# A change to a kernel

A Trainium2 kernel in raw Bass. Each change is traced through the code before it is run; then its result is given, and at the end why.

## The inputs

The reference program's inputs, by name, type and shape:

~~~text
L0_attn_hidden_states: float32 [1, 1024, 512]
L0_attn_Wq: float32 [4096, 512]
L0_attn_bq: float32 [4096]
L0_attn_Wk: float32 [1024, 512]
L0_attn_bk: float32 [1024]
L0_attn_Wv: float32 [1024, 512]
L0_attn_bv: float32 [1024]
L0_attn_Wo: float32 [512, 4096]
L0_attn_M: float32 [8, 128, 128]
L0_attn_z: float32 [8, 128]
L0_ffn_ln_w: float32 [512]
L0_ffn_gate_w: float32 [1792, 512]
L0_ffn_up_w: float32 [1792, 512]
L0_ffn_down_w: float32 [512, 1792]
L1_attn_Wqkv: float32 [512, 544]
L1_attn_Wo: float32 [512, 512]
L1_ffn_base_W: float32 [512, 512]
L1_ffn_gate_W: float32 [28, 512]
L1_ffn_lora_A: float32 [28, 8, 512]
L1_ffn_lora_B: float32 [28, 512, 8]
~~~

## The kernel

This version passes the check below. Parts that the changes do not touch are left out, as marked.

~~~python
from contextlib import ExitStack
import numpy as np
import concourse.bass as bass
from concourse import mybir
F32 = mybir.dt.float32
F32R = mybir.dt.float32r
BF16 = mybir.dt.bfloat16
U32 = mybir.dt.uint32
ALU = mybir.AluOpType
ACT = mybir.ActivationFunctionType
X = mybir.AxisListType.X
P = 128
S = 1024
HID = 512
NT = S // P
KC = HID // P
BANK = 512
LN_EPS = 1e-5
H0, D0, G0 = 8, 128, 4
DEN_EPS = 1e-6
INNER = 1792
NJ = INNER // P
RMS_EPS = 1e-5
HALF = 4
WCH = 2 * KC * P + HID
GW, UW, DW = 0, KC * P, 2 * KC * P
RAW_BUFS = 3
WO_BUFS = 4
HEADS_AT = (0, 2, 5, 8)
WBUFS = 3
H1, D1 = 32, 16
PAIRS = H1 // 2
SCALE = float(D1) ** -0.5
STK = 64
BIAS_ROWS = 6
QHI, QLO = BIAS_ROWS, BIAS_ROWS + 2 * D1
VW = 32
S1_BUFS, S2_BUFS, P_BUFS = 3, 2, 12
LEAD = 2
EARLY_FROM = 3
NE, RANK, SCALING = 28, 8, 2.0
ER = NE * RANK
LG = NE + ER
PHASES = 4
def split12(v):
    v = np.asarray(v, np.float32)
    hi = ((v.view(np.uint32) + np.uint32(0x800)) & np.uint32(0xFFFFF000)).view(np.float32)
    return hi, (v - hi).astype(np.float32)
def constants():
# ... lines 50 to 64 left out
    return {
# ... lines 66 to 70 left out
        "c_iota": np.tile(np.arange(NE, dtype=np.float32), (P, 1)),
    }
def score_pieces(t):
    kw = (t + 1) * P
# ... lines 75 to 86 left out
def attention_slots():
# ... lines 88 to 106 left out
    for last in left:
        slots[start[NT - 1] - LEAD][3][0].append(last)
    enter, busy, at = [], set(), 0
    for t in range(NT):
        at = max(at, (t + 1) * (t + 2) - 1 + 2)
        enter.append(at)
        busy |= set(range(at, at + 6))
        at += 6
    turn3 = []
    for t in range(NT):
        at = enter[t] + 8
        while at in busy:
            at += 1
        busy.add(at)
        turn3.append(at)
    for t in range(NT):
        slots[(t + 1) * (t + 2) + 1][4][0].append((t, "copy"))
        for step, after, place in (("turn0", 0, 4), ("norm0", 1, 2), ("turn1", 1, 4), ("norm1", 2, 2), ("turn2", 2, 4),
                                   ("high", 3, 1), ("low", 3, 3), ("project0", 4, 0), ("project1", 4, 1),
                                   ("project2", 4, 2), ("project3", 4, 3), ("stats", 5, 1), ("apply", 6, 0)):
            slots[enter[t] + after][4][place].append((t, step))
        for step, after, place in (("stats3", -1, 1), ("norm3", 0, 0), ("turn3", 0, 4), ("high3", 1, 1), ("low3", 1, 3)):
# ... lines 129 to 131 left out
def build(nc, A, out):
    ctx = ExitStack()
    with ctx:
        def sb(name, shape, dt=F32):
            return ctx.enter_context(nc.sbuf_tensor(name, shape, dt))
        def sem(name):
            return ctx.enter_context(nc.semaphore(name))
        def sems(name, n):
            return [sem(f"{name}{i}") for i in range(n)]
# ... lines 141 to 160 left out
        shift_t = sb("shift_t", [STK, 2, P], F32R)
# ... lines 162 to 173 left out
        def at(name, start, kb, shape, dt=F32):
            size = int(np.prod(shape[1:])) * mybir.dt.size(dt)
            assert start + int(kb * kib) + size <= b_at + room, (name, start + kb * kib + size - b_at - room)
            return nc.alloc_sbuf_tensor_at(name, shape, dt, offset=start + int(kb * kib))
# ... lines 178 to 186 left out
        m_raw = at("m_raw", c_at, 40, [P, H0, D0])
        m_hi = at("m_hi", c_at, 44, [P, H0, D0], F32R)
        m_lo = at("m_lo", c_at, 48, [P, H0, D0], F32R)
# ... lines 190 to 216 left out
        qt = at("qt", c_at, 0, [P, PAIRS, S], F32R)
        kt = at("kt", c_at, 64, [P, 2, S], F32R)
        ks = at("ks", c_at, 72, [P, 2, 2, STK], F32R)
# ... lines 220 to 230 left out
        at_hi, at_lo = nt_hi[:, 0], nt_lo[:, 0]
        delta3 = at("delta3", c_at, 110, [P, 2, HID])
        psum = ctx.enter_context(nc.psum_tensor("psum", [P, 8, BANK], F32))
        TR = [psum[:, b, :] for b in (6, 7, 6, 4)]
        Q0, SIGT, Y0 = psum[:, 0:2, :], psum[:, 2:4, :], [psum[:, 4, :], psum[:, 5, :]]
        GATE, UP, Y1 = psum[:, 0, :], psum[:, 1, :], psum[:, 2:6, :]
        QP, KVP, STKT = psum[:, 0, :], psum[:, 1, 0:2 * D1], [psum[:, 4, :], psum[:, 5, :]]
        S1 = [psum[:, b, :] for b in (2, 3, 7)]
        S2 = [psum[:, b, :] for b in range(4)]
        PV, BG = psum[:, 5:7, :], psum[:, 4, :]
        O3, L3 = [psum[:, b, :] for b in (0, 1, 5, 6)], [psum[:, 2, 0:LG], psum[:, 3, 0:LG]]
        HT = psum[:, 7, 0:2 * P]
        x_in = sems("x_in", NT)
        id_in, mask_in, bz_in, m_in, tab_in, lnw_in = map(sem, ("id_in", "mask_in", "bz_in", "m_in", "tab_in", "lnw_in"))
# ... lines 245 to 252 left out
        y_done, post_var, post_rstd, delta_ready, x_ready = (
            sems(n, PHASES) for n in ("y_done", "post_var", "post_rstd", "delta_ready", "x_ready"))
        dve_step, act_step, pool_step = sem("dve_step"), sem("act_step"), sem("pool_step")
        mask_ready, mhalf_ready = sem("mask_ready"), sem("mhalf_ready")
        wq_hi_ready, wq_ready, m_hi_ready, m_ready = map(sem, ("wq_hi_ready", "wq_ready", "m_hi_ready", "m_ready"))
# ... lines 258 to 268 left out
        qkv_done, q_hi_ready, k_hi_ready, v_ready, qs_ready, ks_ready, pads_ready, qs_bias = map(
            sem, ("qkv_done", "q_hi_ready", "k_hi_ready", "v_ready", "qs_ready", "ks_ready", "pads_ready", "qs_bias"))
        ktr_done, kt_ready, qtr_done, qt_act, qt_dve = map(sem, ("ktr_done", "kt_ready", "qtr_done", "qt_act", "qt_dve"))
        s1_done, s1_read, shift_ready, shift_t_ready = map(sem, ("s1_done", "s1_read", "shift_ready", "shift_t_ready"))
# ... lines 273 to 281 left out
        s1_base = [sum(len(pieces[u]) + 1 for u in range(t)) for t in range(NT)]
        batch_base = [t * (t + 1) for t in range(NT)]
        early = [(t, n) for t in range(2) for n in range(len(pieces[t]) + 1)]
        share = -(-len(early) // (NT - EARLY_FROM))
        early = [[] for t in range(EARLY_FROM)] + [early[i:i + share] for i in range(0, len(early), share)]
        early += [[] for t in range(NT + 1 - len(early))]
        last_use = 4 * batch_base[NT - 1]
        def s2_bank(use):
            return S2[use % (S2_BUFS if use < last_use else 4)]
        def cols(t):
            return slice(t * P, (t + 1) * P)
        def tile_transpose(p, t):
            if p in (1, 2):
                return mt_hi[:, :, cols(t)], mt_lo[:, :, cols(t)]
            if p == 3:
                return qt[:, 0:KC, cols(t)], qt[:, KC:2 * KC, cols(t)]
            return nt_hi[:, t % 2], nt_lo[:, t % 2]
        def delta_of(p, t):
            if p == 1 and t % HALF >= 2:
                return nx[:, 1, t % 2, :]
            return (delta3 if p == 3 else delta)[:, t % 2, :]
        def f32(ap):
            return ap.bitcast(F32)
        block = ctx.enter_context(nc.Block())
        @block.sync
        def _(sp):
# ... lines 308 to 314 left out
            sp.dma_start(x[:, 1, :], A["x"][0, P:2 * P, :]).then_inc(x_in[1], 16)
            sp.dma_start(m_raw[:], A["m"]).then_inc(m_in, 16)
            sp.dma_start(lnw[:], A["lnw"].broadcast_to([P, HID])).then_inc(lnw_in, 16)
            for h in range(H0):
                if h < NT - 2:
# ... lines 320 to 338 left out
            for t in range(NT):
# ... lines 340 to 346 left out
                if t == 1:
                    sp.wait_ge(qs_bias, 2 * NT)
                    sp.wait_ge(ktr_done, NT)
                    sp.dma_start(wo1_raw[:], A["wo1"]).then_inc(wo1_in, 16)
                if t == 2:
# ... lines 352 to 367 left out
        def _(dve):
            steps = [0]
            def link(ins):
                steps[0] += 1
                ins.then_inc(dve_step, 1)
                dve.wait_ge(dve_step, steps[0])
            def stats(kind, i, src, ready):
                link(dve.bn_stats(bn[:, kind, i, :], src))
                link(dve.bn_aggr(mv[:, kind, i, :], bn[:, kind, i, :]))
                v = mv[:, kind, i, 1:2]
                if kind == 0 and i // NT == 1:
                    ins = dve.tensor_scalar(ve[:, kind, i:i + 1], v, 1.0 + RMS_EPS, LN_EPS * RMS_EPS, ALU.mult, ALU.add)
                else:
                    ins = dve.tensor_scalar(ve[:, kind, i:i + 1], v, LN_EPS, None, ALU.add)
                ins.then_inc(ready, 1)
            def pre_stats(p, t):
                if p == 0:
                    dve.wait_ge(x_in[t], 16)
                else:
                    dve.wait_ge(x_ready[p - 1], t + 1)
                stats(0, p * NT + t, x[:, t, :], pre_var[p])
            def pre_norm(p, t):
                i = p * NT + t
                dve.wait_ge(pre_rstd[p], t + 1)
                if t >= 2:
                    dve.wait_ge(tr_done[p], t - 1)
                dve.tensor_scalar(nx[:, int(p == 1), t % 2, :], x[:, t, :], mv[:, 0, i, 0:1], rstd[:, 0, i:i + 1],
                                  ALU.subtract, ALU.mult).then_inc(nx_unscaled if p == 1 else nx_ready[p], 1)
            def pre_lo(p, t):
                hi, lo = tile_transpose(p, t)
                dve.wait_ge(nt_hi_ready[p], t + 1)
                dve.tensor_tensor(lo, TR[p].rearrange("p (k n) -> p k n", k=KC), f32(hi), ALU.subtract)\
                   .then_inc(nt_ready[p], 1)
            def post_stats(p, t, y):
                dve.wait_ge(y_done[p], t + 1 if p != 1 else t // HALF + 1)
                stats(1, p * NT + t, y, post_var[p])
            def wq_low(k):
                dve.wait_ge(wq_hi_ready, k + 1)
                dve.tensor_tensor(wq_lo[:, k, :], wq_raw[:, k, :], f32(wq_hi[:, k, :]), ALU.subtract)\
                   .then_inc(wq_ready, 1)
            def wo_sum(h):
                dve.wait_ge(wo0_in[h % WO_BUFS], 16 * (h // WO_BUFS + 1))
                if h >= 2:
                    dve.wait_ge(wsum_lo_ready, h - 1)
                dve.tensor_reduce(wsum[:, 0], wo0_raw[:, h % WO_BUFS].rearrange("p g n -> p n g"), X, ALU.add)\
                   .then_inc(wsum_ready[0], 1)
            def wo_low(h):
                dve.wait_ge(wsum_hi_ready, h + 1)
                if h >= 2:
                    dve.wait_ge(mw_done, h - 1)
                dve.tensor_tensor(wsum_lo[:, h % 2], wsum[:, h % 2], f32(wsum_hi[:, h % 2]), ALU.subtract)\
                   .then_inc(wsum_lo_ready, 1)
            def mw_low(h):
                dve.wait_ge(mw_hi_ready, h + 1)
                dve.tensor_tensor(mw_lo[:, h, :], Y0[h % 2], f32(mw_hi[:, h, :]), ALU.subtract).then_inc(mw_ready, 1)
            def q_bias(t):
                dve.wait_ge(q0_done, t + 1)
                if t == 0:
                    dve.wait_ge(bz_in, 32)
                if t:
                    dve.wait_ge(q0_exp, t)
                    dve.wait_ge(q0_relu, t)
                dve.tensor_tensor(q0[:], Q0.rearrange("p a n -> p (a n)"), bq_b[:], ALU.add).then_inc(q0_ready, 1)
            def sigma(t):
                dve.wait_ge(q0_exp, t + 1)
                dve.wait_ge(q0_relu, t + 1)
                if t >= 2:
                    dve.wait_ge(sigt_done, t - 1)
                dve.scalar_tensor_tensor(sig[:, t % 2, :], e0[:], 1.0, q0[:], ALU.min, ALU.add).then_inc(sig_ready, 1)
            def denominator(t):
                dve.wait_ge(prod_ready, t + 1)
                link(dve.tensor_reduce(den[:, t, 0, :], prod[:].rearrange("p (h d) -> p h d", h=H0), X, ALU.add))
                link(dve.tensor_scalar(den[:, t, 1, :], den[:, t, 0, :], DEN_EPS, None, ALU.add))
                dve.reciprocal(den[:, t, 2, :], den[:, t, 1, :]).then_inc(den_ready, 1)
            def sig_low(t):
                dve.wait_ge(sigt_hi_ready, t + 1)
                dve.tensor_tensor(sigt_lo[:], SIGT.rearrange("p a (h n) -> p (a h) n", h=H0 // 2), f32(sigt_hi[:]),
                                  ALU.subtract).then_inc(sigt_ready, 1)
            def hidden(c):
                dve.wait_ge(silu_ready, c + 1)
                dve.wait_ge(u_done, c + 1)
                if c >= 2:
                    dve.wait_ge(hid_ready, c - 1)
                dve.tensor_tensor(hid[:, c % 2, :], silu[:, c % 2, :], UP, ALU.mult).then_inc(hid_f_ready, 1)
            def hidden_low(c):
                dve.wait_ge(hid_hi_ready, c + 1)
                dve.tensor_tensor(hid_lo[:, c % 2, :], hid[:, c % 2, :], f32(hid_hi[:, c % 2, :]), ALU.subtract)\
                   .then_inc(hid_ready, 1)
# ... lines 456 to 458 left out
            wq_low(0)
            pre_lo(0, 0)
            pre_norm(0, 1)
            for k in range(1, KC):
                wq_low(k)
            pre_lo(0, 1)
            dve.wait_ge(m_hi_ready, 1)
            dve.tensor_tensor(m_lo[:], m_raw[:], f32(m_hi[:]), ALU.subtract).then_inc(m_ready, 1)
            dve.wait_ge(mask_in, 16)
            dve.tensor_copy(masks[:], mask_raw[:]).then_inc(mask_ready, 1)
            for i in range(NT + 2):
                if 2 <= i:
                    sig_low(i - 2)
                if 3 <= i:
                    pre_stats(1, i - 3)
                if i + 2 < NT:
                    pre_stats(0, i + 2)
                if 3 <= i:
                    pre_norm(1, i - 3)
                if i == NT + 1:
                    hidden(0)
                first, last = (HEADS_AT[i], HEADS_AT[i + 1]) if i < 3 else (0, 0)
                for h in range(first, last):
                    if h % 2 == 0:
                        wo_sum(h)
                    if h - first < 2:
                        wo_low(h)
                if i < NT:
                    q_bias(i)
                if i + 2 < NT:
                    pre_norm(0, i + 2)
                if i < NT:
                    sigma(i)
# ... lines 492 to 503 left out
            def y1(t):
                return Y1[:, t % HALF, :]
# ... lines 506 to 525 left out
                post_stats(1, t, y1(t))
            for p in range(2):
                dve.memset(f32(kt[STK * (1 - p):STK * (2 - p), p, :]), 0.0).then_inc(pads_ready, 1)
            def q_low(t):
                dve.wait_ge(q_hi_ready, t + 1)
                s = qs[:, t % 2, :, :]
                dve.scalar_tensor_tensor(s[:, :, QLO:QLO + D1], QP.rearrange("p (h d) -> p h d", d=D1), SCALE,
                                         f32(s[:, :, QHI:QHI + D1]), ALU.mult, ALU.subtract).then_inc(qs_ready, 1)
            def k_low(t):
                dve.wait_ge(k_hi_ready, t + 1)
                for r in range(2):
                    ins = dve.tensor_tensor(ks[:, t % 2, r, QHI + D1:QLO], KVP[:, 0:D1],
                                            f32(ks[:, t % 2, r, QHI:QHI + D1]), ALU.subtract)
                    ins.then_inc(ks_ready, 1)
            def q_turned(t):
                for g in (1, 3):
                    dve.wait_ge(qtr_done, 4 * t + g + 1)
                    dve.tensor_copy(qt[:, 4 * g:4 * g + 4, cols(t)],
                                    STKT[g % 2].rearrange("p (j n) -> p j n", j=4)).then_inc(qt_dve, 1)
            def row_maxima(t, n):
                b = t % 2
                use = s1_base[t] + n
                if n < len(pieces[t]):
                    q, j, nh, k0, kw, part = pieces[t][n]
                    dve.wait_ge(s1_done, use + 1)
                    if n == 0 and t >= 2:
                        dve.wait_ge(shift_ready, t - 1)
                    dve.tensor_reduce(rowmax[:, b, part, q, j:j + nh],
                                      S1[use % S1_BUFS][:, 0:nh * kw].rearrange("p (h k) -> p h k", h=nh), X, ALU.max)\
                       .then_inc(s1_read, 1)
                    if n < len(pieces[t]) - 1:
                        return
                    dve.wait_ge(s1_read, use + 1)
                    m = rowmax[:, b, 0, :]
                    if (t + 1) * P > BANK:
                        link(dve.tensor_tensor(wshift[:, b, 0, :], rowmax[:, b, 0, :], rowmax[:, b, 1, :], ALU.max))
                        m = wshift[:, b, 0, :]
                    link(dve.tensor_tensor(wshift[:, b, 1, :], w0[:, t, :], m, ALU.subtract))
                    w = wshift[:, b, 1, :]
                    link(dve.tensor_copy(shift[:, b, :, 0, :].bitcast(F32R), w))
                    dve.tensor_tensor(shift[:, b, :, 1, :], w, shift[:, b, :, 0, :], ALU.subtract)\
                       .then_inc(shift_ready, 1)
                else:
                    dve.wait_ge(s1_done, use + 1)
                    if t >= 2:
                        dve.wait_ge(shift_in[b], 64 * (t // 2))
                    dve.tensor_copy(shift_t[:, b, :], S1[use % S1_BUFS][0:STK, 0:P]).then_inc(s1_read, 1)
                    dve.wait_ge(s1_read, use + 1)
                    dve.sem_inc(shift_t_ready, 1)
            for t in range(NT + 1):
                if t < NT:
                    if 1 <= t <= HALF:
                        pre_stats(2, t + HALF - 1)
                    q_low(t)
                    k_low(t)
                    if 1 <= t <= HALF:
                        pre_norm(2, t + HALF - 1)
                if t >= 1:
                    q_turned(t - 1)
                if 1 <= t <= HALF:
                    pre_lo(2, t + HALF - 1)
                for item in early[t]:
                    row_maxima(*item)
            def back(t, step):
                if step in ("norm0", "norm1"):
                    q = int(step == "norm1")
                    dve.wait_ge(bg_o, 2 * t + q + 1)
                    o = BG.rearrange("p (i g v) -> p i g v", i=4, g=4)
                    r = rsum[:, t % 2, q, :].rearrange("p (i g) -> p i g", i=4)
                    link(dve.reciprocal(r, o[:, :, :, D1]))
                    to = attn.rearrange("p (g i q d) -> p i g q d", g=4, i=4, q=2)[:, :, :, q, :]
                    dve.tensor_tensor(to, o[:, :, :, 0:D1], r.unsqueeze(3).broadcast_to([P, 4, 4, D1]), ALU.mult)\
                       .then_inc(bg_o_read, 1)
                elif step == "low":
                    dve.wait_ge(at_hi_ready, t + 1)
                    dve.tensor_tensor(at_lo, BG.rearrange("p (k n) -> p k n", k=KC), f32(at_hi), ALU.subtract)\
                       .then_inc(bg_a_read, 1)
                elif step == "stats":
                    post_stats(2, t, BG)
                elif step == "stats3":
                    pre_stats(3, t)
                elif step == "norm3":
                    pre_norm(3, t)
                elif step == "low3":
                    pre_lo(3, t)
            def gates(t):
# ... lines 612 to 614 left out
                link(dve.max(top[:, t, :], l))
                dve.tensor_tensor(prob[:, t, 0:1], top[:, t, 1:2], top[:, t, 0:1], ALU.subtract).then_inc(gap_ready, 1)
                link(dve.max_index(topi[:, t, :], top[:, t, :], l))
                link(dve.tensor_copy(top[:, t, 0:2], topi[:, t, 0:2]))
# ... lines 619 to 633 left out
            def h_low(t):
                dve.wait_ge(ht_hi_ready, t + 1)
                dve.tensor_tensor(ht_lo[:, t % 2], HT[0:ER // 2, :].rearrange("p (c n) -> p c n", c=2),
                                  f32(ht_hi[:, t % 2]), ALU.subtract).then_inc(ht_ready, 1)
            def experts(e):
                i = e // 2
                if e % 2 == 0:
                    if i < NT:
                        gates(i)
                else:
                    if 3 <= i:
                        post_stats(3, i - 3, O3[(i - 3) % 4])
                    if 1 <= i <= NT:
                        h_low(i - 1)
# ... lines 648 to 658 left out
        def _(act):
            def split_hi(dst, src, sem_, scale=1.0):
                act.activation(dst, src, ACT.Copy, scale=scale).then_inc(sem_, 1)
            def pre_hi(p, t):
                hi, _ = tile_transpose(p, t)
                act.wait_ge(tr_done[p], t + 1)
                if p == 0 and t >= 2:
                    act.wait_ge(q0_done, t - 1)
                split_hi(hi, TR[p].rearrange("p (k n) -> p k n", k=KC), nt_hi_ready[p])
            def post_apply(p, t, y):
                i = p * NT + t
                act.wait_ge(post_rstd[p], t + 1)
                if p == 1:
                    if t >= HALF:
                        act.wait_ge(x_ready[p], t - HALF + 1)
                elif t >= 2:
                    act.wait_ge(x_ready[p], t - 1)
                act.activation(delta_of(p, t), y, ACT.Identity, bias=mv[:, 1, i, 0:1],
                               scale=rstd[:, 1, i:i + 1]).then_inc(delta_ready[p], 1)
# ... lines 678 to 686 left out
            def sig_high(t):
                act.wait_ge(sigt_done, t + 1)
                if t:
                    act.wait_ge(y_done[0], t)
                split_hi(sigt_hi[:], SIGT.rearrange("p a (h n) -> p (a h) n", h=H0 // 2), sigt_hi_ready)
            def weight_hi(c):
                act.wait_ge(wf_in[c % RAW_BUFS], 16 * (c // RAW_BUFS + 1))
                if c >= WBUFS:
                    act.wait_ge(down_done, c - WBUFS + 1)
                elif c == 0:
                    act.wait_ge(q0_done, NT)
                split_hi(wf_hi[:, c % WBUFS, :], wf_raw[:, c % RAW_BUFS, :], wf_hi_ready)
            def gate_silu(c):
                act.wait_ge(g_done, c + 1)
                if c >= 2:
                    act.wait_ge(hid_f_ready, c - 1)
                act.activation(silu[:, c % 2, :], GATE, ACT.Silu).then_inc(silu_ready, 1)
# ... lines 704 to 714 left out
                def wsum_high(h):
                    act.wait_ge(wsum_ready[h % 2], h // 2 + 1)
                    if h >= 2:
                        act.wait_ge(mw_done, h - 1)
                    split_hi(wsum_hi[:, h % 2], wsum[:, h % 2], wsum_hi_ready)
# ... lines 720 to 758 left out
                if c == NJ:
                    for t in range(HALF):
                        post_apply(1, t, Y1[:, t, :])
            for t in range(HALF, NT):
                post_apply(1, t, Y1[:, t - HALF, :])
            for t in range(NT + 1):
                if t < NT:
                    s = qs[:, t % 2, :, :]
                    act.wait_ge(qkv_done, t + 1)
                    if t == 0:
                        act.wait_ge(pads_ready, 5)
                    if t >= 2:
                        act.wait_ge(qtr_done, 4 * (t - 1))
                    q = QP.rearrange("p (h d) -> p h d", d=D1)
                    act.activation(s[:, :, QHI:QHI + 2 * D1].rearrange("p h (r d) -> p h r d", r=2),
                                   q.unsqueeze(2).broadcast_to([P, H1, 2, D1]), ACT.Copy, scale=SCALE)\
                       .then_inc(q_hi_ready, 1)
                    if t >= 2:
                        act.wait_ge(ktr_done, t - 1)
                    kk = ks[:, t % 2, :, :]
                    act.activation(vals[:, t, 0:D1], KVP[:, D1:2 * D1], ACT.Copy).then_inc(v_ready, 1)
                    act.activation(kk[:, :, QHI:QHI + D1], KVP[:, 0:D1].unsqueeze(1).broadcast_to([P, 2, D1]), ACT.Copy)\
                       .then_inc(act_step, 1)
                    act.activation(kk[:, :, QLO:QLO + D1], KVP[:, 0:D1].unsqueeze(1).broadcast_to([P, 2, D1]), ACT.Copy)\
                       .then_inc(k_hi_ready, 1)
                if t >= 1:
                    u = t - 1
                    act.wait_ge(ktr_done, u + 1)
                    for p in range(2):
                        r = slice(STK * p, STK * (p + 1))
                        act.activation(kt[r, p, cols(u)], STKT[0][r, 0:P], ACT.Copy).then_inc(kt_ready, 1)
                    for g in (0, 2):
                        act.wait_ge(qtr_done, 4 * u + g + 1)
                        act.activation(qt[:, 4 * g:4 * g + 4, cols(u)],
                                       STKT[g % 2].rearrange("p (j n) -> p j n", j=4), ACT.Copy).then_inc(qt_act, 1)
                if 1 <= t <= HALF:
                    pre_hi(2, t + HALF - 1)
            def back(t, step):
                if step == "copy":
                    act.wait_ge(pv_done, batch_base[t] + 2 * (t + 1))
                    if t:
                        act.wait_ge(bg_o, 2 * t)
                    act.activation(o_sb[:], PV, ACT.Copy).then_inc(o_read, 1)
                elif step == "high":
                    act.wait_ge(bg_a, t + 1)
                    if t:
                        act.wait_ge(y_done[2], t)
                    split_hi(at_hi, BG.rearrange("p (k n) -> p k n", k=KC), at_hi_ready)
                elif step == "apply":
                    post_apply(2, t, BG)
                elif step == "high3":
                    pre_hi(3, t)
# ... lines 811 to 826 left out
            for t, kb, p, after, steps_back, e in slots:
                for g in range(4):
                    for u, step in steps_back[g]:
                        back(u, step)
                    if t is not None:
                        use = 4 * batch + g
                        act.wait_ge(s2_done, use + 1)
                        if batch >= P_BUFS // 4 and g == 0:
                            act.wait_ge(pv_done, batch - P_BUFS // 4 + 1)
                        act.activation(probs[:, use % P_BUFS, :], s2_bank(use), ACT.Exp).then_inc(p_ready, 1)
                batch += t is not None
                if e is not None:
                    experts(e)
        @block.gpsimd
        def _(pool):
            steps = [0]
            def link(ins):
                steps[0] += 1
                ins.then_inc(pool_step, 1)
                pool.wait_ge(pool_step, steps[0])
            def power(dst, src):
                return pool.tensor_tensor(dst, src, mhalf[:], ALU.pow)
            def pre_scale(p, t):
                i = p * NT + t
                pool.wait_ge(pre_var[p], t + 1)
                power(rstd[:, 0, i:i + 1], ve[:, 0, i:i + 1]).then_inc(pre_rstd[p], 1)
            def weigh(t):
                pool.wait_ge(nx_unscaled, t + 1)
                n = nx[:, 1, t % 2, :]
                pool.tensor_tensor(n, n, lnw[:], ALU.mult).then_inc(nx_ready[1], 1)
            def post_scale(p, t):
                i = p * NT + t
                pool.wait_ge(post_var[p], t + 1)
                link(power(rstd[:, 1, i:i + 1], ve[:, 1, i:i + 1]))
                m = mv[:, 1, i, 0:1]
                pool.tensor_scalar(m, m, rstd[:, 1, i:i + 1], -1.0, ALU.mult, ALU.mult).then_inc(post_rstd[p], 1)
            def add(p, t):
                pool.wait_ge(delta_ready[p], t + 1)
                pool.tensor_tensor(x[:, t, :], x[:, t, :], delta_of(p, t), ALU.add).then_inc(x_ready[p], 1)
            link(pool.memset(mhalf[:], -0.5))
            link(pool.memset(vals[:], 0.0))
            pool.memset(vals[:, :, D1:D1 + 1], 1.0).then_inc(pads_ready, 1)
            pool.wait_ge(lnw_in, 16)
            pre_scale(0, 0)
            pre_scale(0, 1)
            def weight_lo(c):
                pool.wait_ge(wf_hi_ready, c + 1)
                b, r = c % WBUFS, c % RAW_BUFS
                pool.tensor_tensor(wf_lo[:, b, :], wf_raw[:, r, :], f32(wf_hi[:, b, :]), ALU.subtract)\
                    .then_inc(wf_ready, 1)
            def wo_sum(h):
                b = h % WO_BUFS
                pool.wait_ge(wo0_in[b], 16 * (h // WO_BUFS + 1))
                w = wo0_raw[:, b]
                pool.tensor_tensor(w[:, 0:2], w[:, 0:2], w[:, 2:4], ALU.add).then_inc(wo_half, 1)
                pool.wait_ge(wo_half, h // 2 + 1)
                if h >= 2:
                    pool.wait_ge(wsum_lo_ready, h - 1)
                pool.tensor_tensor(wsum[:, 1], w[:, 0], w[:, 1], ALU.add).then_inc(wsum_ready[1], 1)
            for i in range(NT + 2):
                for h in range(HEADS_AT[min(i, 3)], HEADS_AT[min(i + 1, 3)]):
                    if h % 2:
                        wo_sum(h)
                if 3 <= i:
                    pre_scale(1, i - 3)
                if i + 2 < NT:
# ... lines 893 to 905 left out
            for c in range(2 * NJ):
# ... lines 907 to 921 left out
                if c == 9 + KC:
                    pool.memset(f32(qs[:, :, :, QLO + D1:STK]), 0.0).then_inc(pads_ready, 1)
                if 0 <= c - NJ - 4 < HALF:
                    pre_scale(2, c - NJ - 4)
            pool.wait_ge(hid_ready, 2 * NJ)
            pool.wait_ge(down_done, 2 * NJ)
            pool.memset(f32(ks[:, :, :, QLO + D1:STK]), 0.0).then_inc(pads_ready, 1)
            for t in range(HALF, NT):
                post_scale(1, t)
            for t in range(HALF, NT):
                add(1, t)
            for t in range(NT):
                b = t % 2
                if t >= 2:
                    pool.wait_ge(qtr_done, 4 * (t - 1))
                    pool.wait_ge(ktr_done, t - 1)
                if t == 0:
                    pool.wait_ge(tab_in, 64)
                pool.tensor_copy(qs[:, b, :, 0:BIAS_ROWS], qbias[:, t]).then_inc(qs_bias, 1)
                pool.tensor_copy(ks[:, b, :, 0:BIAS_ROWS],
                                 kbias[:, t, :].unsqueeze(1).broadcast_to([P, 2, BIAS_ROWS])).then_inc(qs_bias, 1)
                if 1 <= t <= HALF:
                    pre_scale(2, t + HALF - 1)
# ... lines 945 to 947 left out
            pool.wait_ge(wo1_hi_ready, 1)
            pool.tensor_tensor(wo1_lo[:], wo1_raw[:], f32(wo1_hi[:]), ALU.subtract).then_inc(wo1_ready, 1)
            def expert_weights(k):
                pool.wait_ge(we_in[k % 2], 16 * (k // 2 + 1))
                pool.tensor_copy(we_hi[:, k, :], we_raw[:, k % 2, :]).then_inc(we_hi_ready, 1)
                pool.wait_ge(we_hi_ready, k + 1)
                pool.tensor_tensor(we_lo[:, k, :], we_raw[:, k % 2, :], f32(we_hi[:, k, :]), ALU.subtract)\
                    .then_inc(we_ready, 1)
            def adapter_weights(c):
                pool.wait_ge(lb_in, 16 * (c + 1))
                pool.tensor_copy(lb_hi[:, c, :], lb_raw[:]).then_inc(lb_hi_ready, 1)
                pool.wait_ge(lb_hi_ready, c + 1)
                pool.tensor_tensor(lb_lo[:, c, :], lb_raw[:], f32(lb_hi[:, c, :]), ALU.subtract).then_inc(lb_ready, 1)
# ... lines 961 to 977 left out
        def _(pe):
            def product(dst, hi, lo, w_hi, w_lo, first, last):
                pe.matmul(dst, hi, w_hi, start=first, stop=False, skip_group_check=True)
                pe.matmul(dst, hi, w_lo, start=False, stop=False, skip_group_check=True)
                return pe.matmul(dst, lo, w_hi, start=False, stop=last, skip_group_check=True)
            def turn(dst, src):
                return pe.transpose(dst, src, ident[:])
            def pre_turn(p, t):
                pe.wait_ge(nx_ready[p], t + 1)
                if t:
                    pe.wait_ge(nt_ready[p], t)
                for k in range(KC):
                    ins = turn(TR[p][:, k * P:(k + 1) * P], nx[:, int(p == 1), t % 2, k * P:(k + 1) * P])
                ins.then_inc(tr_done[p], 1)
# ... lines 992 to 1011 left out
            for i in range(NT + 2):
# ... lines 1013 to 1024 left out
                if i < 3:
                    if i == 0:
                        pe.wait_ge(m_ready, 1)
                    for h in range(HEADS_AT[i], HEADS_AT[i + 1]):
                        pe.wait_ge(wsum_lo_ready, h + 1)
# ... lines 1030 to 1033 left out
                if 2 <= i < NT + 2:
# ... lines 1035 to 1038 left out
                    if t >= 2:
                        pe.wait_ge(delta_ready[0], t - 1)
                    for h in range(H0):
                        ins = product(Y0[t % 2], sigt_hi[:, h], sigt_lo[:, h], mw_hi[:, h], mw_lo[:, h],
# ... lines 1043 to 1060 left out
            def down(c):
                b, j = c % WBUFS, c % NJ
                pe.wait_ge(hid_ready, c + 1)
                w = slice(DW, DW + HID)
                for m in range(HALF):
                    if c == NJ:
                        pe.wait_ge(delta_ready[1], m + 1)
                    ins = product(Y1[:, m, :], hid_hi[:, c % 2, m * P:(m + 1) * P], hid_lo[:, c % 2, m * P:(m + 1) * P],
                                  wf_hi[:, b, w], wf_lo[:, b, w], j == 0, j == NJ - 1)
                ins.then_inc(down_done, 1)
                if j == NJ - 1:
                    pe.wait_ge(down_done, c + 1)
                    pe.sem_inc(y_done[1], 1)
            for c in range(2 * NJ):
# ... lines 1075 to 1077 left out
                if c == 1:
                    pe.wait_ge(delta_ready[0], NT)
                    pre_turn(1, NT - 1)
                if 0 <= c - NJ - 4 < HALF:
                    pre_turn(2, c - NJ - 4)
                if c:
                    down(c - 1)
            down(2 * NJ - 1)
            def s1_item(t, n):
                use = s1_base[t] + n
                dst = S1[use % S1_BUFS]
                if use >= S1_BUFS:
                    pe.wait_ge(s1_read, use - S1_BUFS + 1)
                if n == len(pieces[t]):
                    pe.wait_ge(shift_ready, t + 1)
                    pe.transpose(dst[0:STK, 0:P], shift[:, t % 2].rearrange("p q s j -> p (q s j)"), ident[:])\
                      .then_inc(s1_done, 1)
                    return
                q, j, nh, k0, kw, part = pieces[t][n]
                diagonal = k0 + kw == (t + 1) * P
                for i in range(nh):
                    ins = pe.matmul(dst[:, i * kw:(i + 1) * kw], qt[:, j + i, cols(t)], kt[:, q, k0:k0 + kw],
                                    start=(i == 0), stop=not diagonal, skip_group_check=True)
                if diagonal:
                    ins = pe.matmul(dst[:, 0:nh * kw].rearrange("p (h k) -> p h k", h=nh)[:, :, kw - P:kw],
                                    masks[:, 0, :], masks[:, 1, :].unsqueeze(1).broadcast_to([P, nh, P]),
                                    start=False, stop=True, skip_group_check=True)
                ins.then_inc(s1_done, 1)
            pe.wait_ge(wkv_ready, KC)
            for t in range(NT + 1):
                if t < NT:
                    pe.wait_ge(nt_ready[2], t + 1)
                    if t:
                        pe.wait_ge(qs_ready, t)
                        pe.wait_ge(ks_ready, 2 * t)
                        pe.wait_ge(v_ready, t)
                    for dst, w in ((QP, slice(0, HID)), (KVP, slice(HID, HID + 2 * D1))):
                        for k in range(KC):
                            ins = product(dst, mt_hi[:, k, cols(t)], mt_lo[:, k, cols(t)], wkv_hi[:, k, w], wkv_lo[:, k, w],
                                          k == 0, k == KC - 1)
                    ins.then_inc(qkv_done, 1)
                if t >= 1:
                    u = t - 1
                    if u == 0:
                        pe.wait_ge(delta_ready[1], NT)
                    pe.wait_ge(qs_bias, 2 * t)
                    pe.wait_ge(ks_ready, 2 * t)
                    if u:
                        pe.wait_ge(qt_act, 2 * u)
                    turn(STKT[0][:, 0:P], f32(ks[:, u % 2].rearrange("p r c -> p (r c)"))).then_inc(ktr_done, 1)
                    pe.wait_ge(qs_ready, t)
                    if u:
                        pe.wait_ge(qt_dve, 2 * u)
                    for g in range(4):
                        if g == 0:
                            pe.wait_ge(kt_ready, 2 * (u + 1))
                        if g == 2:
                            pe.wait_ge(qt_act, 2 * u + 1)
                        if g == 3:
                            pe.wait_ge(qt_dve, 2 * u + 1)
                        for j in range(4):
                            pair = 4 * g + j
                            ins = turn(STKT[g % 2][:, j * P:(j + 1) * P],
                                       f32(qs[:, u % 2, 2 * pair:2 * pair + 2, :].rearrange("p q c -> p (q c)")))
                        ins.then_inc(qtr_done, 1)
                if 1 <= t <= HALF:
                    pre_turn(2, t + HALF - 1)
                if early[t]:
                    pe.wait_ge(mask_ready, 1)
                    pe.wait_ge(delta_ready[1], NT)
                    last = early[t][-1][0]
                    pe.wait_ge(qt_act, 2 * (last + 1))
                    pe.wait_ge(qt_dve, 2 * (last + 1))
                for item in early[t]:
                    s1_item(*item)
            def s2_piece(use, t, kb, p, g):
                dst = s2_bank(use)
                if use < last_use + 2:
                    if use >= S2_BUFS:
                        pe.wait_ge(p_ready, use - S2_BUFS + 1)
                elif use < last_use + 4:
                    pe.wait_ge(s1_read, s1_base[NT - 1] + len(pieces[NT - 1]) + 1)
                else:
                    pe.wait_ge(p_ready, use - 4 + 1)
                diagonal = kb == t
                ins = pe.matmul(dst, kt[:, p, cols(kb)], qt[:, 4 * g:4 * g + 4, cols(t)],
# ... lines 1164 to 1168 left out
            def values(batch, t, kb, p):
                pe.wait_ge(p_ready, 4 * batch + 4)
                if kb == 0 and p == 0 and t:
                    pe.wait_ge(o_read, t)
                for g in range(4):
                    ins = pe.matmul(PV[VW * g:VW * (g + 1), p, :], vals[:, kb, :],
                                    probs[:, (4 * batch + g) % P_BUFS, :], start=(kb == 0), stop=(kb == t),
                                    skip_group_check=True)
                ins.then_inc(pv_done, 1)
            def back(t, step):
                if step in ("turn0", "turn1"):
                    q = int(step == "turn1")
                    if q == 0:
                        pe.wait_ge(o_read, t + 1)
                        if t:
                            pe.wait_ge(delta_ready[2], t)
                        if turned3_before[t]:
                            pe.wait_ge(nt_ready[3], turned3_before[t])
                    else:
                        pe.wait_ge(bg_o_read, 2 * t + 1)
                    for i in range(4):
                        ins = turn(BG[:, i * P:(i + 1) * P], o_sb[:, q, i * P:(i + 1) * P])
                    ins.then_inc(bg_o, 1)
                elif step == "turn2":
                    pe.wait_ge(bg_o_read, 2 * t + 2)
                    for k in range(KC):
                        ins = turn(BG[:, k * P:(k + 1) * P], attn[:, k * P:(k + 1) * P])
                    ins.then_inc(bg_a, 1)
                elif step[:-1] == "project":
                    k = int(step[-1])
                    if k == 0:
                        pe.wait_ge(bg_a_read, t + 1)
                        if t == 0:
                            pe.wait_ge(wo1_ready, 1)
                    ins = product(BG, at_hi[:, k], at_lo[:, k], wo1_hi[:, k], wo1_lo[:, k], k == 0, k == KC - 1)
                    if k == KC - 1:
                        ins.then_inc(y_done[2], 1)
                elif step == "turn3":
                    pe.wait_ge(delta_ready[2], projected_before[t])
                    pre_turn(3, t)
# ... lines 1209 to 1265 left out
    def hidden_major(w):
        return w.T.reshape(KC, P, w.shape[0]).transpose(1, 0, 2)
# ... lines 1268 to 1286 left out
def kernel(**inputs):
# ... lines 1288 to 1291 left out
    for name, a in {**layouts({n: np.asarray(v) for n, v in inputs.items()}), **constants()}.items():
        a = np.ascontiguousarray(a)
        arrays[f"in_{name}"] = a
        aps[name] = nc.dram_tensor(f"in_{name}", a.shape, mybir.dt.from_np(a.dtype), kind="ExternalInput").ap()
    out = nc.dram_tensor("out_0", (1, S, HID), F32, kind="ExternalOutput").ap()
# ... lines 1297 to 1300 left out
~~~

## The check

Each version is built for the chip and then run in the instruction-level simulator with its race detector on. The run must end, and the outputs must be finite and agree with the reference within bounds. A version can fail by a data race, a semaphore race, a deadlock, NaN or inf, wrong values, a read of memory that it has not written, or a refusal by the build. The simulator fills memory that was never written with NaN and refuses most reads of bytes that still belong to an earlier tile.

## Change 1, to the kernel above

~~~diff
--- before.py
+++ after.py
@@ -114,7 +114,7 @@
         at += 6
     turn3 = []
     for t in range(NT):
-        at = enter[t] + 8
+        at = max(enter[t] + 8, start[NT - 1])
         while at in busy:
             at += 1
         busy.add(at)
@@ -234,7 +234,7 @@
         TR = [psum[:, b, :] for b in (6, 7, 6, 4)]
         Q0, SIGT, Y0 = psum[:, 0:2, :], psum[:, 2:4, :], [psum[:, 4, :], psum[:, 5, :]]
         GATE, UP, Y1 = psum[:, 0, :], psum[:, 1, :], psum[:, 2:6, :]
-        QP, KVP, STKT = psum[:, 0, :], psum[:, 1, 0:2 * D1], [psum[:, 4, :], psum[:, 5, :]]
+        QP, KVP, STKT = [psum[:, 0, :], psum[:, 1, :]], psum[:, 7, 0:2 * D1], [psum[:, 4, :], psum[:, 5, :]]
         S1 = [psum[:, b, :] for b in (2, 3, 7)]
         S2 = [psum[:, b, :] for b in range(4)]
         PV, BG = psum[:, 5:7, :], psum[:, 4, :]
@@ -286,6 +286,8 @@
         early = [[] for t in range(EARLY_FROM)] + [early[i:i + share] for i in range(0, len(early), share)]
         early += [[] for t in range(NT + 1 - len(early))]
         last_use = 4 * batch_base[NT - 1]
+        def s1_bank(use):
+            return S1[use % (S1_BUFS if use >= s1_base[2] else 2)]
         def s2_bank(use):
             return S2[use % (S2_BUFS if use < last_use else 4)]
         def cols(t):
@@ -462,8 +464,6 @@
             for k in range(1, KC):
                 wq_low(k)
             pre_lo(0, 1)
-            dve.wait_ge(m_hi_ready, 1)
-            dve.tensor_tensor(m_lo[:], m_raw[:], f32(m_hi[:]), ALU.subtract).then_inc(m_ready, 1)
             dve.wait_ge(mask_in, 16)
             dve.tensor_copy(masks[:], mask_raw[:]).then_inc(mask_ready, 1)
             for i in range(NT + 2):
@@ -481,8 +481,8 @@
                 for h in range(first, last):
                     if h % 2 == 0:
                         wo_sum(h)
-                    if h - first < 2:
-                        wo_low(h)
+                for h in range(first, min(first + 2, last)):
+                    wo_low(h)
                 if i < NT:
                     q_bias(i)
                 if i + 2 < NT:
@@ -529,7 +529,7 @@
             def q_low(t):
                 dve.wait_ge(q_hi_ready, t + 1)
                 s = qs[:, t % 2, :, :]
-                dve.scalar_tensor_tensor(s[:, :, QLO:QLO + D1], QP.rearrange("p (h d) -> p h d", d=D1), SCALE,
+                dve.scalar_tensor_tensor(s[:, :, QLO:QLO + D1], QP[t % 2].rearrange("p (h d) -> p h d", d=D1), SCALE,
                                          f32(s[:, :, QHI:QHI + D1]), ALU.mult, ALU.subtract).then_inc(qs_ready, 1)
             def k_low(t):
                 dve.wait_ge(k_hi_ready, t + 1)
@@ -551,7 +551,7 @@
                     if n == 0 and t >= 2:
                         dve.wait_ge(shift_ready, t - 1)
                     dve.tensor_reduce(rowmax[:, b, part, q, j:j + nh],
-                                      S1[use % S1_BUFS][:, 0:nh * kw].rearrange("p (h k) -> p h k", h=nh), X, ALU.max)\
+                                      s1_bank(use)[:, 0:nh * kw].rearrange("p (h k) -> p h k", h=nh), X, ALU.max)\
                        .then_inc(s1_read, 1)
                     if n < len(pieces[t]) - 1:
                         return
@@ -569,20 +569,19 @@
                     dve.wait_ge(s1_done, use + 1)
                     if t >= 2:
                         dve.wait_ge(shift_in[b], 64 * (t // 2))
-                    dve.tensor_copy(shift_t[:, b, :], S1[use % S1_BUFS][0:STK, 0:P]).then_inc(s1_read, 1)
+                    dve.tensor_copy(shift_t[:, b, :], s1_bank(use)[0:STK, 0:P]).then_inc(s1_read, 1)
                     dve.wait_ge(s1_read, use + 1)
                     dve.sem_inc(shift_t_ready, 1)
             for t in range(NT + 1):
-                if t < NT:
-                    if 1 <= t <= HALF:
-                        pre_stats(2, t + HALF - 1)
-                    q_low(t)
-                    k_low(t)
-                    if 1 <= t <= HALF:
-                        pre_norm(2, t + HALF - 1)
                 if t >= 1:
                     q_turned(t - 1)
                 if 1 <= t <= HALF:
+                    pre_stats(2, t + HALF - 1)
+                if t < NT:
+                    q_low(t)
+                    k_low(t)
+                if 1 <= t <= HALF:
+                    pre_norm(2, t + HALF - 1)
                     pre_lo(2, t + HALF - 1)
                 for item in early[t]:
                     row_maxima(*item)
@@ -762,6 +761,16 @@
             for t in range(HALF, NT):
                 post_apply(1, t, Y1[:, t - HALF, :])
             for t in range(NT + 1):
+                if t >= 1:
+                    u = t - 1
+                    act.wait_ge(ktr_done, u + 1)
+                    for p in range(2):
+                        r = slice(STK * p, STK * (p + 1))
+                        act.activation(kt[r, p, cols(u)], STKT[0][r, 0:P], ACT.Copy).then_inc(kt_ready, 1)
+                    for g in (0, 2):
+                        act.wait_ge(qtr_done, 4 * u + g + 1)
+                        act.activation(qt[:, 4 * g:4 * g + 4, cols(u)],
+                                       STKT[g % 2].rearrange("p (j n) -> p j n", j=4), ACT.Copy).then_inc(qt_act, 1)
                 if t < NT:
                     s = qs[:, t % 2, :, :]
                     act.wait_ge(qkv_done, t + 1)
@@ -769,7 +778,7 @@
                         act.wait_ge(pads_ready, 5)
                     if t >= 2:
                         act.wait_ge(qtr_done, 4 * (t - 1))
-                    q = QP.rearrange("p (h d) -> p h d", d=D1)
+                    q = QP[t % 2].rearrange("p (h d) -> p h d", d=D1)
                     act.activation(s[:, :, QHI:QHI + 2 * D1].rearrange("p h (r d) -> p h r d", r=2),
                                    q.unsqueeze(2).broadcast_to([P, H1, 2, D1]), ACT.Copy, scale=SCALE)\
                        .then_inc(q_hi_ready, 1)
@@ -781,16 +790,6 @@
                        .then_inc(act_step, 1)
                     act.activation(kk[:, :, QLO:QLO + D1], KVP[:, 0:D1].unsqueeze(1).broadcast_to([P, 2, D1]), ACT.Copy)\
                        .then_inc(k_hi_ready, 1)
-                if t >= 1:
-                    u = t - 1
-                    act.wait_ge(ktr_done, u + 1)
-                    for p in range(2):
-                        r = slice(STK * p, STK * (p + 1))
-                        act.activation(kt[r, p, cols(u)], STKT[0][r, 0:P], ACT.Copy).then_inc(kt_ready, 1)
-                    for g in (0, 2):
-                        act.wait_ge(qtr_done, 4 * u + g + 1)
-                        act.activation(qt[:, 4 * g:4 * g + 4, cols(u)],
-                                       STKT[g % 2].rearrange("p (j n) -> p j n", j=4), ACT.Copy).then_inc(qt_act, 1)
                 if 1 <= t <= HALF:
                     pre_hi(2, t + HALF - 1)
             def back(t, step):
@@ -851,6 +850,8 @@
                 pool.wait_ge(pre_var[p], t + 1)
                 power(rstd[:, 0, i:i + 1], ve[:, 0, i:i + 1]).then_inc(pre_rstd[p], 1)
             def weigh(t):
+                if t == 0:
+                    pool.wait_ge(lnw_in, 16)
                 pool.wait_ge(nx_unscaled, t + 1)
                 n = nx[:, 1, t % 2, :]
                 pool.tensor_tensor(n, n, lnw[:], ALU.mult).then_inc(nx_ready[1], 1)
@@ -866,7 +867,6 @@
             link(pool.memset(mhalf[:], -0.5))
             link(pool.memset(vals[:], 0.0))
             pool.memset(vals[:, :, D1:D1 + 1], 1.0).then_inc(pads_ready, 1)
-            pool.wait_ge(lnw_in, 16)
             pre_scale(0, 0)
             pre_scale(0, 1)
             def weight_lo(c):
@@ -883,6 +883,8 @@
                 if h >= 2:
                     pool.wait_ge(wsum_lo_ready, h - 1)
                 pool.tensor_tensor(wsum[:, 1], w[:, 0], w[:, 1], ALU.add).then_inc(wsum_ready[1], 1)
+            pool.wait_ge(m_hi_ready, 1)
+            pool.tensor_tensor(m_lo[:], m_raw[:], f32(m_hi[:]), ALU.subtract).then_inc(m_ready, 1)
             for i in range(NT + 2):
                 for h in range(HEADS_AT[min(i, 3)], HEADS_AT[min(i + 1, 3)]):
                     if h % 2:
@@ -1085,9 +1087,13 @@
             down(2 * NJ - 1)
             def s1_item(t, n):
                 use = s1_base[t] + n
-                dst = S1[use % S1_BUFS]
-                if use >= S1_BUFS:
+                dst = s1_bank(use)
+                if use >= s1_base[2] + S1_BUFS:
                     pe.wait_ge(s1_read, use - S1_BUFS + 1)
+                elif use >= s1_base[2]:
+                    pe.wait_ge(s1_read, s1_base[2])
+                elif use >= 2:
+                    pe.wait_ge(s1_read, use - 1)
                 if n == len(pieces[t]):
                     pe.wait_ge(shift_ready, t + 1)
                     pe.transpose(dst[0:STK, 0:P], shift[:, t % 2].rearrange("p q s j -> p (q s j)"), ident[:])\
@@ -1105,32 +1111,33 @@
                 ins.then_inc(s1_done, 1)
             pe.wait_ge(wkv_ready, KC)
             for t in range(NT + 1):
+                u = t - 1
+                if u >= 0:
+                    if u == 0:
+                        pe.wait_ge(delta_ready[1], NT)
+                    else:
+                        pe.wait_ge(qt_act, 2 * u)
+                    pe.wait_ge(qs_bias, 2 * t)
+                    pe.wait_ge(ks_ready, 2 * t)
+                    turn(STKT[0][:, 0:P], f32(ks[:, u % 2].rearrange("p r c -> p (r c)"))).then_inc(ktr_done, 1)
                 if t < NT:
                     pe.wait_ge(nt_ready[2], t + 1)
+                    if t >= 2:
+                        pe.wait_ge(qs_ready, t - 1)
                     if t:
-                        pe.wait_ge(qs_ready, t)
-                        pe.wait_ge(ks_ready, 2 * t)
                         pe.wait_ge(v_ready, t)
-                    for dst, w in ((QP, slice(0, HID)), (KVP, slice(HID, HID + 2 * D1))):
+                    for dst, w in ((QP[t % 2], slice(0, HID)), (KVP, slice(HID, HID + 2 * D1))):
                         for k in range(KC):
                             ins = product(dst, mt_hi[:, k, cols(t)], mt_lo[:, k, cols(t)], wkv_hi[:, k, w], wkv_lo[:, k, w],
                                           k == 0, k == KC - 1)
                     ins.then_inc(qkv_done, 1)
-                if t >= 1:
-                    u = t - 1
-                    if u == 0:
-                        pe.wait_ge(delta_ready[1], NT)
-                    pe.wait_ge(qs_bias, 2 * t)
-                    pe.wait_ge(ks_ready, 2 * t)
-                    if u:
-                        pe.wait_ge(qt_act, 2 * u)
-                    turn(STKT[0][:, 0:P], f32(ks[:, u % 2].rearrange("p r c -> p (r c)"))).then_inc(ktr_done, 1)
+                if u >= 0:
                     pe.wait_ge(qs_ready, t)
-                    if u:
-                        pe.wait_ge(qt_dve, 2 * u)
                     for g in range(4):
                         if g == 0:
                             pe.wait_ge(kt_ready, 2 * (u + 1))
+                        if g == 1 and u:
+                            pe.wait_ge(qt_dve, 2 * u)
                         if g == 2:
                             pe.wait_ge(qt_act, 2 * u + 1)
                         if g == 3:
~~~

### Trace

1. The diff, hunk by hunk.
 - `attention_slots`: each `turn3` slot is floored at `start[NT - 1]`.
 - PSUM names: `QP` becomes banks 0 and 1, and `KVP` moves from bank 1 to bank 7.
 - `s1_bank(use)` is new: two banks (2, 3) before `s1_base[2]`, then three.
 - DVE prologue: the `m_lo` subtract leaves DVE. A later hunk puts it on Pool before Pool's `i` loop.
 - DVE heads loop: `wo_low` leaves the `wo_sum` loop for a second loop, `range(first, min(first + 2, last))`.
 - `q_low` and the ACT query copy index `QP[t % 2]`; `row_maxima` uses `s1_bank`.
 - The DVE and ACT `t` loops put the turned copies of tile t-1 ahead of the splits of tile t.
 - Pool: the wait on `lnw_in` moves into `weigh(0)`.
 - PE: new waits in `s1_item`; the key turn is hoisted above the QKV products; the waits on `qs_ready` and `qt_dve` move.

2. `turn3`. With `enter` = 3, 9, 15, 21, 31, 43, 57, 73, and taking `start[7]` as about 56 (its definition is left out), the turns fall near 56, 63 to 68, and 81. Could two turns meet in bank 4? `pre_turn` waits `nt_ready[3] >= t`, and where two turns are in neighbouring slots, `low3` sits at place 3 of the slot whose place 4 holds the next turn. BG's earlier readers are covered by `pe.wait_ge(delta_ready[2], projected_before[t])`. The Pool lines that follow this order are left out, so nothing is charged to them.

3. `QP` in two banks. For t=2, bank 0 was last read by `q_low(0)`, and the new wait `qs_ready >= t - 1` = 1 covers that read. For t=7, `qs_ready >= 6` covers `q_low(5)`. Bank 1 held `UP`; `down(2 * NJ - 1)` waits `hid_ready` 2·NJ, which follows the last `hidden` read. Both banks are ordered.

4. `KVP` in bank 7. `TR[1]` used that bank, and the later gate products depend on its split; the lines of `gate_up` are left out. For t >= 1 the hoisted `ks_ready >= 2 * t` plus `v_ready >= t` precede the overwrite. S1 takes bank 7 only from `s1_base[2]`, after the t=8 trip has waited `ks_ready >= 16`, so the last KVP read by `k_low(7)` is over.

5. `s1_bank`. In the early part, use 2 writes bank 2 after `s1_read >= 1`, and use 3 writes bank 3 after `s1_read >= 2`. The first three later uses wait `s1_read >= s1_base[2]`, and from there the wait is `use - 2`. Each bank's previous reader is finished at every change of mapping.

6. `m_lo` on Pool. The operands are SBUF tensors, which Pool can reach, and no PSUM bank is involved. The wait `m_hi_ready >= 1` travels with the subtract, and PE still waits `m_ready >= 1`. The ACT line that makes `m_hi` is left out. In the old order DVE also stopped on `m_hi_ready` before `wo_sum(0)`, so ACT could not need a DVE head sum before making it.

7. The heads loop. `HEADS_AT = (0, 2, 5, 8)`.
 - i=0 covers h=0, 1. Old and new both run `wo_sum(0)`, `wo_low(0)`, `wo_low(1)`, and `wsum_lo_ready` reaches 2.
 - i=1 covers h=2, 3, 4. The old order was `wo_sum(2)`, `wo_low(2)`, `wo_low(3)`, `wo_sum(4)`. The new order is `wo_sum(2)`, `wo_sum(4)`, `wo_low(2)`, `wo_low(3)`.
 - i=2 covers h=5, 6, 7. The new order is `wo_sum(6)`, `wo_low(5)`, `wo_low(6)`.

8. Does `wo_sum(4)` wait on something now behind it? The code is `if h >= 2: dve.wait_ge(wsum_lo_ready, h - 1)`. For h=2 the value is 1, already met. For h=4 the value is 3. The count entering i=1 is 2, from `wo_low(0)` and `wo_low(1)`. The third increment belongs to `wo_low(2)`, whose `.then_inc(wsum_lo_ready, 1)` now stands after `wo_sum(4)` in DVE's stream. A wait holds the instructions that follow it on that engine: the Trainium skill's overview gives each engine its own instruction stream and program counter. DVE therefore stops at 2 against 3.

9. Could another increment supply the third count? `wo_low` holds the only printed increment of `wsum_lo_ready`. A low part for head 4 itself would need `wsum` of head 4, which is the sum being held. Heads 2 and 3 have their low parts in the second loop of this same trip, behind the blocked wait. Pool only waits on the semaphore: `wo_sum(3)` there needs 2 and goes through. A stray early increment would also have let the old code overwrite `wsum[:, 0]` before its low part was taken, so none is plausible.

10. How the stall spreads. PE waits `wsum_lo_ready >= h + 1` in its own heads loop, so head 2 needs 3 and PE stops in trip i=1. DVE never reaches `q_bias(1)` or `sigma(1)`. ACT and Pool then run out of input. Slower DMA or a different engine pace changes nothing, because the wait and its only supplier are on one in-order stream.

11. For i=2, `wo_sum(6)` needs 5, which is the low part of head 4. Its call lies in lines that are left out, but this trip is never reached.

12. The reordered `t` loops, briefly. At t=1, PE turns keys (`ktr_done` 1), makes QP[1], then needs `kt_ready` 2 from ACT's first block, which needs only `ktr_done` 1. Group 3 needs `qt_dve` 1 from `q_turned(0)`, which needs `qtr_done` 2. At t=2 the key turn needs `qt_act` 2 and `ks_ready` 4, both from trip 1. No cycle shows there.

13. The `lnw_in` move: `weigh(0)` is the first printed reader of `lnw`, and its wait precedes the multiply.

14. Weighing. One fault was found, and it holds on every schedule: DVE's `wo_sum(4)` waits for count 3 ahead of the `wo_low(2)` that makes it. It is met in the second trip of the first phase, before any changed PSUM bank is used. The forecast is a hang.

Verdict before the run: it deadlocks (chance of passing: 3 in 100).

### Result

The version deadlocked.

~~~text
DeadlockException: Deadlock detected!
simulate(): machine quiescent with 6 timeline(s) still parked — deadlock:
  Core 0: DVE waits for an instruction of its own.
  Core 0: DVE is stuck at I-341 (TensorReduce, kernel.py:414): wsum_lo_ready (Sem185) is 2 and must be >= 3. DVE I-344 (TensorTensor, kernel.py:420) would add 1, but comes 2 instructions after this wait, on the same engine; 5 more instructions would add to it.
  Core 0: PL is stuck at I-3698 (EventSemaphore, just before kernel.py:902): sig_ready (Sem193) is 1 and must be >= 2. DVE I-357 (TensorScalarPtr, kernel.py:438) would add 1, but comes 10 instructions after I-341, where DVE is stuck; 6 more instructions would add to it.
  Core 0: PE is stuck at I-4204 (EventSemaphore, just before kernel.py:982): wsum_lo_ready (Sem185) is 2 and must be >= 3. DVE I-344 (TensorTensor, kernel.py:420) would add 1, but comes 2 instructions after I-341, where DVE is stuck; 5 more instructions would add to it.
  Core 0: ACT is stuck at I-2291 (EventSemaphore, just before kernel.py:725): q0_ready (Sem190) is 1 and must be >= 2. DVE I-351 (TensorTensor, kernel.py:432) would add 1, but comes 6 instructions after I-341, where DVE is stuck; 6 more instructions would add to it.
  Core 0: SP is stuck at I-139 (EventSemaphore, just before kernel.py:336): mw_ready (Sem188) is 2 and must be >= 8. DVE I-359 (TensorTensor, kernel.py:424) would add 1, but comes 11 instructions after I-341, where DVE is stuck; 5 more instructions would add to it.
~~~

## Trying a fix

Step 8 found this: DVE's I-341 is `wo_sum(4)`, holding `wsum_lo_ready` at 2 against 3, and I-344, two later, is `wo_low(2)`. The split loop is at fault. Heads 2 and 3 need their low parts before `wo_sum(4)`, so `wo_low` must rejoin the loop over `h`.

~~~diff
--- before.py
+++ after.py
@@ -482,6 +482,6 @@
                     if h % 2 == 0:
                         wo_sum(h)
-                for h in range(first, min(first + 2, last)):
-                    wo_low(h)
+                    if h - first < 2:
+                        wo_low(h)
                 if i < NT:
                     q_bias(i)
~~~

In trip 1 the order becomes `wo_sum(2)`, `wo_low(2)`, `wo_low(3)`, `wo_sum(4)`, so the count is 4 when 3 is needed. Trip 2 also regains its old order. The patch adds no count and no storage. The risk lies in later parts this deadlock hid: the bank moves, the reordered tile loops, and the delayed `turn3` slots against left-out Pool lines. The printed waits for the first two balance. Chance of passing: 85 in 100.

The patched version passed the check.

The pass confirms the order `wo_low(2)`, `wo_low(3)`, `wo_sum(4)`; the patched version was not run on a chip. The patch cures the fault but gives up the split of the heads loop. "Heads 2 and 3 need their low parts before" overstates: count 3 needs only head 2's. "`wo_low` must rejoin the loop" is false too: issuing `wo_sum(4)` after a separate low loop would do. The other hunks passed only together.

## Why change 1 failed

The deciding rule comes from code and message: a wait whose only next supplier stands behind it in the same stream cannot end. A chip would hang too: the Trainium skill's architecture page gives each engine its own instruction stream and program counter, and its hang page names unsatisfiable waits (not run).

Before the change, the interleaved loop in trip i=1 issued both low parts between its two head sums, so the later sum's wait could be met.

The trace in hindsight. Step 8 decided it and holds. The message also settles step 9: I-344 and 5 more instructions add to `wsum_lo_ready`, so 2 + 6 = 8, one per head, with no other early supplier. The last argument of step 9 leaves out that the old DVE stream issued `wo_low(2)` ahead of `wo_sum(4)`: a stray increment would not have changed that issue order, but would have let `wo_sum(4)` pass its wait and overwrite `wsum[:, 0]` without proof that that low part was taken. Step 10's stalls of PE and ACT match. Steps 2, 4, 6 and 11 leaned on left-out lines; "about 56" for `start[7]` was an estimate. The failing run stopped before the changed PSUM banks and `t` loops. The patched version keeps those changes, so the check found no fault in them together.

To carry over. When a loop that interleaves two steps on one engine is split into two loops, recompute for each trip the count that every wait needs. Confirm that each needed increment from the same engine is still issued ahead of the wait, and that each one from another engine depends on nothing behind the wait, especially in a trip that runs the waiting step more than once.
